# A change to a kernel

A Trainium2 kernel in raw Bass. Each change is traced through the code before it is run; then its result is given, and at the end why.

## The inputs

From the reference program:

~~~python
kernel_name = 'mk_adaln_ffn_d2_seqx_r4_dd6d52'
~~~

The reference program's inputs, by name, type and shape:

~~~text
x: float32 [128, 64, 1024]
cond_128: float32 [128, 128]
fside_S_0: float32 [64]
L0_cond_W0: float32 [128, 128]
L0_cond_b0: float32 [128]
L0_cond_W1: float32 [128, 128]
L0_cond_b1: float32 [128]
L0_cond_W2: float32 [128, 8]
L0_cond_b2: float32 [8]
L0_cond_weight: float32 [8, 64, 64, 1]
L0_cond_bias_k: float32 [8, 64]
L0_ffn_A: float32 [1024, 128]
L0_ffn_B: float32 [1024, 128]
L0_ffn_bias: float32 [1024]
L1_cond_weight: float32 [64, 16, 9]
L1_cond_c_weight: float32 [64, 128]
L1_ffn_W_up: float32 [1024, 1024]
L1_ffn_gate_w: float32 [4, 1024]
L1_ffn_expert_bias: float32 [4]
L1_ffn_lora_A: float32 [4, 8, 1024]
L1_ffn_lora_B: float32 [4, 1024, 8]
~~~

## The kernel

This version passes the check below. Parts that the changes do not touch are left out, as marked.

~~~python
import concourse.bass as bass
from concourse import mybir
from contextlib import ExitStack
NB = 128
C = 64
L = 1024
RK = 128
E = 4
R = 8
NG = 4
NS = 32
NT = 64
WC = 36 + L
CH = [(0, 292), (548, 512), (292, 256)]
OFF = [36, 0, 0]
SL = [(0, 2), (4, 8), (2, 4)]
XR = 6
YR = 3
def adaln_ffn(nc, xT, xP, mlp, wkx, Bd, Ad, biasP, ccT, fsX, Td, Wd, Ld, ebias, out):
    fp32 = mybir.dt.float32
    f32r = mybir.dt.float32r
    ALU = mybir.AluOpType
    ACT = mybir.ActivationFunctionType
    AX = mybir.AxisListType
    agbD = nc.dram_tensor("agb_scratch", (NB, C), fp32, kind="Internal").ap()
    aggD = nc.dram_tensor("agg_scratch", (NB, C, C), fp32, kind="Internal").ap()
    ctx = ExitStack()
    with ctx:
        place = {"": (nc.sbuf_base + 31) // 32 * 32}
        def sb(name, shape, dt=fp32):
            size = 4
            for n in shape[1:]:
                size *= n
            place[name] = place[""]
            place[""] += (size + 31) // 32 * 32
            assert place[""] <= nc.sbuf_usable_end, (name, place[""], nc.sbuf_usable_end)
            return nc.alloc_sbuf_tensor_at(name, shape, dt, offset=place[name])
        def over(name, base, shape, start=0, dt=fp32):
            return nc.alloc_sbuf_tensor_at(name, shape, dt, offset=place[base] + 4 * start)
# ... lines 40 to 42 left out
        Ah = sb("Ah", [128, 8, 128], f32r)
        Al = sb("Al", [128, 8, 128], f32r)
        Ar = over("Ar", "Al", [128, 8, 128])
        Bh = sb("Bh", [128, 8, RK], f32r)
        Bl = sb("Bl", [128, 8, RK], f32r)
        Br = over("Br", "Bl", [128, 8, RK])
        Th = sb("Th", [128, NG, 3, 128], f32r)
        Tl = sb("Tl", [128, NG, 3, 128], f32r)
        Tr = over("Tr", "Tl", [128, NG, 3, 128])
        Ls = sb("Ls", [99, L], f32r)
# ... lines 53 to 55 left out
        cbn = sb("cbn", [128, NS, 2])
        cb3 = sb("cb3", [128, NT, 3])
        gsB = sb("gsB", [128, 36])
        csB = sb("csB", [128, 1])
        fsB = sb("fsB", [128, 2])
# ... lines 61 to 67 left out
        agb = sb("agb", [128, 256])
# ... lines 69 to 71 left out
        x1 = sb("x1", [128, XR, 8, 129])
# ... lines 73 to 88 left out
        O = [ctx.enter_context(nc.psum_tensor(f"O{i}", [128, 512], fp32)) for i in range(3)]
        F = [ctx.enter_context(nc.psum_tensor(f"F{i}", [128, 512], fp32)) for i in range(5)]
# ... lines 91 to 107 left out
        agbs = small[:, 768:832]
        ats = over("ats", "Xh", [128, 24], 1024)
        atsT = over("atsT", "Xh", [24, 128], 1056, f32r)
        wkr = over("wkr", "yh", [24, C * C + C])
        wks = over("wks", "yh", [24, C * C + C], 0, f32r)
        wkh = over("wkh", "Wh", [24, C * C + C], 4 * WC, f32r)
        stage = over("stage", "x1", [128, C * C], 2 * 8 * 129)
        ccX = over("ccX", "yl", [128, 2, 4, 2, 4, 16], 1088)
        onesr = over("onesr", "yl", [128, 128], 2112, f32r)
        Lr = over("Lr", "Xh", [96, L], 1536)
        Xr2 = over("Xr2", "yl", [128, 8, 129], 2240)
        def sem(name):
            return ctx.enter_context(nc.semaphore(name))
        g_con, g_wk, g_cc = (sem(n) for n in ("g_con", "g_wk", "g_cc"))
        d_mlp, d_wk, d_b, d_a, d_bi, d_cc, d_fs, d_t, d_l, d_eb = (
            sem(n) for n in ("d_mlp", "d_wk", "d_b", "d_a", "d_bi", "d_cc", "d_fs", "d_t", "d_l", "d_eb"))
        d_w = [sem(f"d_w{k}") for k in range(8)]
        d_z, d_abw, d_gw, d_ag, d_gg, d_st = (
            sem(n) for n in ("d_z", "d_abw", "d_gw", "d_ag", "d_gg", "d_st"))
        d_x = [sem(f"d_x{j}") for j in range(XR)]
        d_rx = [sem(f"d_rx{q}") for q in range(2)]
        p_mlp, p_ag, p_agb, p_b, p_cb, p_ws = (sem(n) for n in ("p_mlp", "p_ag", "p_agb", "p_b", "p_cb", "p_ws"))
        p_u, p_tu, p_v, p_o, p_p, p_c, p_cc, p_zt, p_dl = (sem(n) for n in ("p_u", "p_tu", "p_v", "p_o", "p_p", "p_c", "p_cc", "p_zt", "p_dl"))
        a_mlp, a_wk, a_b, a_ag, a_a, a_t, a_l, a_w, a_ws = (sem(n) for n in ("a_mlp", "a_wk", "a_b", "a_ag", "a_a", "a_t", "a_l", "a_w", "a_ws"))
        a_txh, a_u, a_tu, a_vh, a_xs, a_bi, a_pc, a_yh, a_zt = (sem(n) for n in ("a_txh", "a_u", "a_tu", "a_vh", "a_xs", "a_bi", "a_pc", "a_yh", "a_zt"))
        v_mlp, v_wk, v_ag, v_agb, v_b, v_cs, v_a, v_t, v_cb, v_l, v_w, v_ws = (
            sem(n) for n in ("v_mlp", "v_wk", "v_ag", "v_agb", "v_b", "v_cs", "v_a", "v_t", "v_cb", "v_l", "v_w", "v_ws"))
        v_txl, v_v, v_vl, v_x1, v_d, v_xs, v_ty, v_yl, v_z, v_f = (sem(n) for n in ("v_txl", "v_v", "v_vl", "v_x1", "v_d", "v_xs", "v_ty", "v_yl", "v_z", "v_f"))
        AGB = (O[0], O[1], O[2], F[0], F[1], F[2], F[3], O[0])
        def wkc(j):
            return slice(1024 * j, 1024 * j + (1024 if j < 3 else 1088))
        def pbank(s, g):
            return O[1] if s == 0 and g % 2 == 1 else F[4]
        def raw(s, q):
            return Xr2 if s == 0 and q == 1 else Xr
        def x1_half(s, i):
            o = x1[:, (2 * s + i // 2) % XR]
            return o[:, 0:4, 1:129] if i % 2 == 0 else o[:, 4:8, 0:128]
        block = ctx.enter_context(nc.Block())
        @block.sync
        def _(sp):
            def load_xT(s):
                if s >= NS:
                    return
                if s > 0:
                    sp.wait_ge(p_u, s)
                sp.dma_start(xTr[:, :, :], xT[s]).then_inc(d_z, 16)
            def load_x(t):
                if t >= NT:
                    return
                if t >= XR:
                    sp.wait_ge(v_f, 3 * (t - XR) + 3)
                sp.dma_start(x1[:, t % XR], xP[t]).then_inc(d_x[t % XR], 16)
            def load_agb(s):
                if s >= NS:
                    return
                sp.wait_ge(v_v, s)
                src = agbD[4 * s:4 * s + 4, :].rearrange("(a b) o -> a (b o)", a=1).broadcast_to([128, 256])
                sp.dma_start(agb[:, :], src).then_inc(d_ag, 16)
            def load_agg(s):
                if s >= NS:
                    return
                sp.wait_ge(p_v, s)
                if s == 1:
                    for b in range(4):
                        h, t = b % 2, b // 2
                        sp.dma_start(agg[64 * h:64 * h + 64, t, 64 * h:64 * h + 64],
                                     stage[4 + b:5 + b, :].rearrange("p (i o) -> p i o", i=C)).then_inc(d_gg, 16)
                    return
                for h in range(2):
                    src = aggD[4 * s + h:4 * s + 4:2, :, :].rearrange("t i o -> i t o")
                    sp.dma_start(agg[64 * h:64 * h + 64, :, 64 * h:64 * h + 64], src).then_inc(d_gg, 16)
            def rx(s, q):
                if s >= NS:
                    return
                sp.wait_ge(v_x1, 4 * s + 2 * q + 2)
                if s > 0:
                    sp.wait_ge(v_xs, 2 * s + q)
                for g in range(2):
                    for b in range(4):
                        p0 = 64 * g + 16 * b
                        sp.dma_start(raw(s, q)[:, 4 * g + b, :], x1[p0:p0 + 16, (2 * s + q) % XR, :, :]).then_inc(d_rx[q], 16)
            def store(t):
                sp.wait_ge(v_f, 3 * t + 3)
                sp.dma_start(out[t], osb[:, :, :]).then_inc(d_st, 16)
            sp.dma_start(pack, mlp).then_inc(d_mlp, 16)
            sp.dma_start(wkr[:, :], wkx).then_inc(d_wk, 16)
            load_xT(0)
            sp.dma_start(Br[:, :, :], Bd).then_inc(d_b, 16)
            sp.dma_start(ccs, ccT).then_inc(d_cc, 16)
            sp.dma_start(fsB[:, :], fsX).then_inc(d_fs, 16)
            sp.dma_start(ebb[:, :], ebias.rearrange("(a n) -> a n", a=1).broadcast_to([128, E])).then_inc(d_eb, 16)
            sp.dma_start(Ar[:, :, :], Ad).then_inc(d_a, 16)
            sp.dma_start(Tr[:, :, 0:2, :], Td).then_inc(d_t, 16)
            sp.dma_start(biasb[:, :], biasP.rearrange("(o n) -> o n", o=1).broadcast_to([128, L])).then_inc(d_bi, 16)
            load_x(0)
            load_x(1)
            for k in range(8):
                sp.dma_start(Wr[:, k, :], Wd[:, k, :]).then_inc(d_w[k], 16)
            sp.dma_start(Lr[:, :], Ld).then_inc(d_l, 16)
            load_xT(1)
            load_agg(1)
            load_agb(1)
            rx(0, 0)
            sp.wait_ge(d_gw, 16)
            sp.wait_ge(d_gg, 128)
            load_x(2)
            load_x(3)
            load_xT(2)
            load_agg(2)
            load_agb(2)
            load_x(4)
            load_x(5)
            rx(1, 0)
            rx(1, 1)
            for it in range(NS):
                load_xT(it + 3)
                load_agg(it + 3)
                load_agb(it + 3)
                rx(it + 2, 0)
                store(2 * it)
                load_x(2 * it + 6)
                rx(it + 2, 1)
                store(2 * it + 1)
                load_x(2 * it + 7)
            sp.wait_ge(d_st, 16 * NT)
        @block.gpsimd
        def _(pool):
# ... lines 236 to 248 left out
            pool.tensor_copy(wkh[:, wkc(1)], wkr[:, wkc(1)]).then_inc(g_wk, 1)
            pool.memset(onesr[:, :].bitcast(fp32), 1.0).then_inc(g_con, 1)
            for i in range(E):
                pool.memset(wts[:, i:i + 1], float(E - i)).then_inc(g_con, 1)
# ... lines 253 to 258 left out
        def _(act):
            def copy(dst, src):
                return act.activation(dst, src, ACT.Copy)
            def txh(s):
                if s >= NS:
                    return
                act.wait_ge(d_z, 16 * (s + 1))
                copy(xTh[:, :, :], xTr[:, :, :]).then_inc(a_txh, 1)
            def ut(s):
                if s >= NS:
                    return
                act.wait_ge(p_u, s + 1)
                if s > 0:
                    act.wait_ge(v_vl, s)
                copy(u[:, :], F[4][:, 0:256]).then_inc(a_u, 1)
            def tuu(s):
                if s >= NS:
                    return
                act.wait_ge(p_tu, s + 1)
                copy(u[:, :], F[4][:, 0:256]).then_inc(a_tu, 1)
            def vhi(s):
                if s >= NS:
                    return
                act.wait_ge(v_v, s + 1)
                copy(vh[:, :, :, :, :].rearrange("p q g b n -> p b (q g) n"),
                     v[:, :].rearrange("p (b g n) -> p b g n", b=4, g=4)).then_inc(a_vh, 1)
            def bias(s):
                if s >= NS:
                    return
                for i in range(4):
                    if s == 0 and i == 0:
                        act.wait_ge(d_bi, 16)
                    if s == 0:
                        act.wait_ge((v_ag, a_ag)[(3 + i) % 2 == 0], (3 + i) // 2 + 1)
                    if s == 1:
                        act.wait_ge(v_ty, i + 1)
                    if s == 2:
                        act.wait_ge(v_x1, 4 + i + 1)
                    if s > 2:
                        act.wait_ge(v_ty, 4 * (s - 2) + i + 1)
                    copy(F[i][:, :], biasb[:, 512 * (i % 2):512 * (i % 2) + 512]).then_inc(a_bi, 1)
            def xs(s, q):
                if s >= NS:
                    return
                act.wait_ge(v_d, 2 * s + q + 1)
                copy(Xh[:, q, 2], raw(s, q)[:, :, 1:128:2])
                copy(Xh[:, q, 0:2], Xd[:, q, 0:2]).then_inc(a_xs, 1)
            def pc(s, g):
                if s >= NS:
                    return
                act.wait_ge(p_p, 4 * s + g + 1)
                if s == 0:
                    act.wait_ge(v_x1, g + 1)
                elif s + 1 < NS:
                    act.wait_ge(v_x1, 4 * (s + 1) + g + 1)
                else:
                    act.wait_ge(v_ty, 4 * (s - 1) + g + 1)
                copy(F[g][:, :].rearrange("p (b e i) -> p b e i", b=4, e=2),
                     pbank(s, g)[:, 0:256].rearrange("p (b i) -> p b i", b=4).unsqueeze(2).broadcast_to([128, 4, 2, 64])).then_inc(a_pc, 1)
            def ys(s, q):
                if s >= NS:
                    return
                t = 2 * s + q
                act.wait_ge(v_ty, 4 * s + 2 * q + 2)
                copy(yh[:, t % YR], yr[:, t % YR]).then_inc(a_yh, 1)
            def zt(t):
                act.wait_ge(p_zt, t + 1)
                copy(zst[:, :], O[2][0:99, 0:128]).then_inc(a_zt, 1)
            def evac(c):
                act.wait_ge(p_ag, c + 1)
                copy(stage[:, 512 * c:512 * c + 512], AGB[c][:, :]).then_inc(a_ag, 1)
            def w(k):
                act.wait_ge(d_w[k], 16)
                copy(Wh[:, k, :], Wr[:, k, :]).then_inc(a_w, 1)
            act.wait_ge(p_mlp, 1)
            act.activation(h1, F[4][:, 0:128], ACT.Gelu, bias=b0s).then_inc(a_mlp, 1)
            act.wait_ge(p_mlp, 2)
            act.activation(h2, F[4][:, 128:256], ACT.Gelu, bias=b1s).then_inc(a_mlp, 1)
            act.wait_ge(v_mlp, 2)
            act.activation(atn, att, ACT.Exp, bias=nmx, accum_out=ssum).then_inc(a_mlp, 1)
            act.wait_ge(d_wk, 16)
            copy(wkh[:, wkc(2)], wkr[:, wkc(2)]).then_inc(a_wk, 1)
            copy(wkh[:, wkc(3)], wkr[:, wkc(3)]).then_inc(a_wk, 1)
            act.wait_ge(d_b, 16)
            copy(Bh[:, :, :], Br[:, :, :]).then_inc(a_b, 1)
            txh(0)
            evac(0)
            evac(2)
            evac(4)
            evac(6)
            act.wait_ge(v_ag, 4)
            act.wait_ge(a_ag, 4)
            act.wait_ge(g_con, 6)
            for b in range(4):
                h, t = b % 2, b // 2
                act.dma_start(agg[64 * h:64 * h + 64, t, 64 * h:64 * h + 64],
                              stage[b:b + 1, :].rearrange("p (i o) -> p i o", i=C)).then_inc(d_gg, 16)
            act.wait_ge(v_agb, 1)
            act.dma_start(agbD, agbs).then_inc(d_abw, 16)
            act.wait_ge(d_a, 16)
            copy(Ah[:, :, :], Ar[:, :, :]).then_inc(a_a, 1)
            w(0)
            act.wait_ge(d_abw, 16)
            act.dma_start(agb[:, :], agbD[0:4, :].rearrange("(a b) o -> a (b o)", a=1).broadcast_to([128, 256])).then_inc(d_ag, 16)
            act.dma_start(aggD.rearrange("n i o -> n (i o)"), stage[:, :]).then_inc(d_gw, 16)
            act.wait_ge(v_t, 1)
            copy(Th[:, :, :, :], Tr[:, :, :, :]).then_inc(a_t, 1)
            w(1)
            ut(0)
            tuu(0)
            bias(0)
            w(2)
            w(3)
            vhi(0)
            act.wait_ge(v_wk, 4)
            for k in range(4, 8):
                w(k)
            act.wait_ge(p_cb, 2)
            act.wait_ge(d_abw, 16)
            act.wait_ge(v_x1, 4)
            for g in range(2):
                for b in range(4):
                    p0 = 64 * g + 16 * b
                    act.dma_start(raw(0, 1)[:, 4 * g + b, :], x1[p0:p0 + 16, 1, :, :]).then_inc(d_rx[1], 16)
            act.wait_ge(d_l, 16)
            copy(Ls[0:96, :], Lr[:, :]).then_inc(a_l, 1)
            txh(1)
            xs(0, 0)
            act.wait_ge(v_l, 1)
            xs(0, 1)
            for c in range(3):
                act.wait_ge(p_ws, c + 1)
                copy(Ls[96:99, 128 * SL[c][0]:128 * SL[c][1]], O[c][96:99, OFF[c]:CH[c][1]]).then_inc(a_ws, 1)
            ut(1)
            tuu(1)
            vhi(1)
            pc(0, 0)
            pc(0, 1)
            pc(0, 2)
            ys(0, 0)
            pc(0, 3)
            ys(0, 1)
            bias(1)
            txh(2)
            xs(1, 0)
            bias(2)
            for it in range(NS):
                ut(it + 2)
                tuu(it + 2)
                vhi(it + 2)
                xs(it + 1, 1)
                zt(2 * it)
                txh(it + 3)
                pc(it + 1, 0)
                pc(it + 1, 1)
                pc(it + 1, 2)
# ... lines 415 to 418 left out
                zt(2 * it + 1)
                bias(it + 3)
        @block.vector
        def _(dve):
            def txl(s, h):
                if s >= NS:
                    return
                dve.wait_ge(a_txh, s + 1)
                part = slice(4 * h, 4 * h + 4)
                dve.tensor_tensor(xTl[:, part, :], xTr[:, part, :], xTh[:, part, :].bitcast(fp32), ALU.subtract).then_inc(v_txl, 1)
            def vv(s):
                if s >= NS:
                    return
                dve.wait_ge(p_v, s + 1)
                dve.wait_ge(d_ag, 16 * (s + 1))
                if s == 0:
                    dve.wait_ge(v_cs, 1)
                else:
                    dve.wait_ge(v_vl, s)
                dve.scalar_tensor_tensor(out=v[:, :], in0=agb[:, :], scalar=csB[:, 0:1], in1=F[4][:, 0:256],
                                         op0=ALU.mult, op1=ALU.add).then_inc(v_v, 1)
            def vlo(s):
                if s >= NS:
                    return
                dve.wait_ge(a_vh, s + 1)
                dve.tensor_tensor(vl[:, :, :, :, :].rearrange("p q g b n -> p b (q g) n"),
                                  v[:, :].rearrange("p (b g n) -> p b g n", b=4, g=4),
                                  vh[:, :, :, :, :].bitcast(fp32).rearrange("p q g b n -> p b (q g) n"),
                                  ALU.subtract).then_inc(v_vl, 1)
            def addx(s, i):
                if s >= NS:
                    return
                if i % 2 == 0:
                    t = 2 * s + i // 2
                    dve.wait_ge(d_x[t % XR], 16 * (t // XR + 1))
                dve.wait_ge(p_o, 4 * s + i + 1)
                dst = x1_half(s, i)
                dve.tensor_tensor(dst, F[i][:, :].rearrange("p (c a) -> p c a", c=4), dst, ALU.add).then_inc(v_x1, 1)
            def xd(s, q):
                if s >= NS:
                    return
                dve.wait_ge(d_rx[q], 128 * (s + 1))
                if s > 0:
                    dve.wait_ge(p_c, 4 * (s - 1) + 2 * q + 2)
                x_ = raw(s, q)
                dve.tensor_tensor(Xd[:, q, 0], x_[:, :, 0:128:2], x_[:, :, 1:128:2], ALU.subtract)
                dve.tensor_tensor(Xd[:, q, 1], x_[:, :, 2:129:2], x_[:, :, 1:128:2], ALU.subtract).then_inc(v_d, 1)
            def xs(s, q):
                if s >= NS:
                    return
                dve.wait_ge(a_xs, 2 * s + q + 1)
                dve.tensor_tensor(Xl[:, q, 2], raw(s, q)[:, :, 1:128:2], Xh[:, q, 2].bitcast(fp32), ALU.subtract)
                dve.tensor_tensor(Xl[:, q, 0:2], Xd[:, q, 0:2], Xh[:, q, 0:2].bitcast(fp32), ALU.subtract).then_inc(v_xs, 1)
            def ty(s, g):
                if s >= NS:
                    return
                t = 2 * s + g // 2
                if g % 2 == 0 and t >= YR:
                    dve.wait_ge(p_cc, 3 * (t - YR) + 3)
                dve.wait_ge(p_c, 4 * s + g + 1)
                dve.transpose(yr[:, t % YR].rearrange("p (k r) (g b n) -> p g b k r n", r=2, g=2, b=4)[:, g % 2],
                              F[g][:, :].rearrange("p (b i) -> p b i", i=32)).then_inc(v_ty, 1)
            def ys(s, q):
                if s >= NS:
                    return
                t = 2 * s + q
                dve.wait_ge(a_yh, t + 1)
                dve.tensor_tensor(yl[:, t % YR], yr[:, t % YR], yh[:, t % YR].bitcast(fp32), ALU.subtract).then_inc(v_yl, 1)
            def zc(t):
                zz = zs[:, 0:96].rearrange("p (t n) -> p t n", t=3)
                dve.wait_ge(p_cc, 3 * t + 1)
                dve.scalar_tensor_tensor(out=zl[:, :], in0=gsB[:, :], scalar=cbn[:, t // 2, t % 2:t % 2 + 1], in1=O[0][:, 0:36],
                                         op0=ALU.mult, op1=ALU.add).then_inc(v_z, 1)
                if t > 0:
                    dve.wait_ge(p_zt, t)
                dve.tensor_copy(zs[:, 96:99].bitcast(f32r), cb3[:, t, :])
                dve.wait_ge(v_z, 8 * t + 1)
                dve.tensor_tensor(lg[:, :], zl[:, 0:4], ebb[:, :], ALU.add).then_inc(v_z, 1)
                dve.wait_ge(v_z, 8 * t + 2)
                dve.reduce_max(mx[:, :], lg[:, :], AX.X).then_inc(v_z, 1)
# ... lines 499 to 508 left out
                dve.wait_ge(v_z, 8 * t + 6)
                dve.tensor_copy(zz[:, 0::2, :].bitcast(f32r), zm[:, :].unsqueeze(1).broadcast_to([128, 2, 32])).then_inc(v_z, 1)
                dve.wait_ge(v_z, 8 * t + 7)
                dve.tensor_tensor(zz[:, 1, :].bitcast(f32r), zm[:, :], zz[:, 0, :], ALU.subtract).then_inc(v_z, 1)
            def f(t, c):
                lo, hi = SL[c]
                xs_ = x1[:, t % XR, lo:hi, 1:129] if c != 1 else x1[:, t % XR, lo:hi, 0:128]
                if c == 0 and t > 0:
                    dve.wait_ge(d_st, 16 * t)
                dve.wait_ge(p_dl, 3 * t + c + 1)
                dve.tensor_tensor(osb[:, lo:hi, :], O[c][:, OFF[c]:CH[c][1]].rearrange("p (c a) -> p c a", c=hi - lo), xs_,
                                  ALU.add).then_inc(v_f, 1)
            def evac(c):
                dve.wait_ge(p_ag, c + 1)
                dve.tensor_copy(stage[:, 512 * c:512 * c + 512], AGB[c][:, :]).then_inc(v_ag, 1)
            def w(k):
                dve.wait_ge(a_w, k + 1)
                dve.tensor_tensor(Wl[:, k, :], Wr[:, k, :], Wh[:, k, :].bitcast(fp32), ALU.subtract).then_inc(v_w, 1)
            dve.wait_ge(p_mlp, 3)
            dve.tensor_tensor(att, F[4][:, 384:392], b2s, ALU.add).then_inc(v_mlp, 1)
            dve.wait_ge(v_mlp, 1)
            dve.tensor_reduce(nmx, att, AX.X, ALU.max, negate=True).then_inc(v_mlp, 1)
            dve.wait_ge(a_mlp, 3)
            dve.reciprocal(rs, ssum).then_inc(v_mlp, 1)
            dve.wait_ge(v_mlp, 3)
            dve.tensor_scalar(att, atn, rs, None, ALU.mult).then_inc(v_mlp, 1)
            dve.wait_ge(v_mlp, 4)
            dve.tensor_copy(ats[:, 16:24].bitcast(f32r), att).then_inc(v_mlp, 1)
            dve.wait_ge(v_mlp, 5)
            dve.tensor_tensor(ats[:, 8:16].bitcast(f32r), ats[:, 16:24], att, ALU.subtract).then_inc(v_mlp, 1)
            dve.tensor_scalar(ats[:, 0:8].bitcast(f32r), ats[:, 16:24], -1.0, None, ALU.mult).then_inc(v_mlp, 1)
            dve.wait_ge(g_con, 5)
            for j in range(4):
                if j < 2:
                    dve.wait_ge(g_wk, j + 1)
                else:
                    dve.wait_ge(a_wk, j - 1)
                dve.scalar_tensor_tensor(out=wks[:, wkc(j)], in0=wkr[:, wkc(j)], scalar=low[0:24, 0:1], in1=wkh[:, wkc(j)].bitcast(fp32),
                                         op0=ALU.mult, op1=ALU.subtract).then_inc(v_wk, 1)
                if j == 0:
                    dve.wait_ge(p_mlp, 4)
                    dve.tensor_copy(atsT[:, :], O[0][0:24, 0:128]).then_inc(v_mlp, 1)
            evac(1)
            dve.wait_ge(a_b, 1)
            dve.tensor_tensor(Bl[:, :, :], Br[:, :, :], Bh[:, :, :].bitcast(fp32), ALU.subtract).then_inc(v_b, 1)
            evac(3)
            evac(5)
            evac(7)
            dve.wait_ge(p_agb, 1)
            dve.tensor_copy(agbs, F[4][:, 256:320]).then_inc(v_agb, 1)
            txl(0, 0)
            txl(0, 1)
            dve.wait_ge(a_a, 1)
            dve.tensor_tensor(Al[:, :, :], Ar[:, :, :], Ah[:, :, :].bitcast(fp32), ALU.subtract).then_inc(v_a, 1)
            dve.wait_ge(d_t, 16)
            dve.tensor_tensor(Tr[:, :, 2, :], Tr[:, :, 0, :], Tr[:, :, 1, :], ALU.add).then_inc(v_t, 1)
            dve.wait_ge(p_b, 1)
            dve.tensor_copy(csB[:, :], O[2][:, 64:65]).then_inc(v_cs, 1)
            w(0)
            dve.wait_ge(a_t, 1)
            dve.tensor_tensor(Tl[:, :, :, :], Tr[:, :, :, :], Th[:, :, :, :].bitcast(fp32), ALU.subtract).then_inc(v_t, 1)
            w(1)
            dve.wait_ge(d_fs, 16)
            dve.wait_ge(p_cb, 2)
            for q in range(2):
                dve.tensor_scalar(cbn[:, :, q], O[2][:, 32 * q:32 * q + 32], fsB[:, q:q + 1], None, ALU.add).then_inc(v_cb, 1)
            cbf = cbn[:, :, :].rearrange("p s q -> p (s q)")
            dve.wait_ge(v_cb, 2)
            dve.tensor_copy(cb3[:, :, 2].bitcast(f32r), cbf).then_inc(v_cb, 1)
            vv(0)
            w(2)
            vlo(0)
            w(3)
            addx(0, 0)
            addx(0, 1)
            addx(0, 2)
            addx(0, 3)
            for k in range(4, 8):
                w(k)
            dve.wait_ge(a_l, 1)
            dve.tensor_tensor(Ls[64:96, :], Lr[64:96, :], Ls[64:96, :].bitcast(fp32), ALU.subtract).then_inc(v_l, 1)
            xd(0, 0)
            xd(0, 1)
            xs(0, 0)
            xs(0, 1)
            txl(1, 0)
            txl(1, 1)
            dve.wait_ge(v_cb, 3)
            dve.tensor_tensor(cb3[:, :, 1].bitcast(f32r), cb3[:, :, 2], cbf, ALU.subtract).then_inc(v_cb, 1)
            dve.tensor_scalar(cb3[:, :, 0].bitcast(f32r), cb3[:, :, 2], -1.0, None, ALU.mult).then_inc(v_cb, 1)
            dve.wait_ge(a_ws, 1)
            dve.tensor_copy(gsB[:, :], O[0][:, 0:36]).then_inc(v_ws, 1)
            for c in range(3):
                lo, hi = 128 * SL[c][0], 128 * SL[c][1]
                dve.wait_ge(a_ws, c + 1)
                dve.scalar_tensor_tensor(out=Ls[96:99, lo:hi], in0=O[c][96:99, OFF[c]:CH[c][1]], scalar=low[96:99, 1:2],
                                         in1=Ls[96:99, lo:hi].bitcast(fp32), op0=ALU.mult, op1=ALU.subtract).then_inc(v_ws, 1)
            vv(1)
            vlo(1)
            ty(0, 0)
            ty(0, 1)
            ys(0, 0)
            ty(0, 2)
            ty(0, 3)
            ys(0, 1)
            for i in range(4):
                addx(1, i)
            xd(1, 0)
            txl(2, 0)
            txl(2, 1)
            xs(1, 0)
            dve.wait_ge(d_eb, 16)
            dve.wait_ge(v_cb, 5)
            for it in range(NS):
                t = 2 * it
                xd(it + 1, 1)
                zc(t)
                vv(it + 2)
                vlo(it + 2)
                xs(it + 1, 1)
                addx(it + 2, 0)
                addx(it + 2, 1)
                f(t, 0)
                addx(it + 2, 2)
                addx(it + 2, 3)
                f(t, 1)
# ... lines 635 to 643 left out
                zc(t + 1)
                xs(it + 2, 0)
                ys(it + 1, 1)
                f(t + 1, 0)
                f(t + 1, 1)
                f(t + 1, 2)
        @block.tensor
        def _(pe):
            def unit_u(s):
                if s >= NS:
                    return
                pe.wait_ge(v_txl, 2 * s + 2)
                if s == 0:
                    pe.wait_ge(v_b, 1)
                    pe.wait_ge(v_agb, 1)
                else:
                    pe.wait_ge(v_v, s)
                if s > 1:
                    pe.wait_ge(a_pc, 4 * (s - 1))
                for c in range(8):
                    pe.matmul(F[4][:, 0:256], Bh[:, c, :], xTh[:, c, :], start=c == 0, stop=False)
                    pe.matmul(F[4][:, 0:256], Bh[:, c, :], xTl[:, c, :], start=False, stop=False)
                    last = pe.matmul(F[4][:, 0:256], Bl[:, c, :], xTh[:, c, :], start=False, stop=c == 7)
                last.then_inc(p_u, 1)
            def unit_tu(s):
                if s >= NS:
                    return
                pe.wait_ge(a_u, s + 1)
                pe.transpose(F[4][:, 0:128], u[:, 0:128], ident[:, :])
                pe.transpose(F[4][:, 128:256], u[:, 128:256], ident[:, :]).then_inc(p_tu, 1)
            def unit_v(s):
                if s >= NS:
                    return
                pe.wait_ge(a_tu, s + 1)
                pe.wait_ge(d_gg, 32 * s + 64 + 32 * min(s, 1))
                pe.matmul(F[4][:, 0:128], u[:, 0:128], agg[:, 0, :], start=True, stop=True)
                pe.matmul(F[4][:, 128:256], u[:, 128:256], agg[:, 1, :], start=True, stop=True).then_inc(p_v, 1)
            def unit_o(s, i):
                if s >= NS:
                    return
                q, h = i // 2, i % 2
                if i == 0:
                    pe.wait_ge(v_vl, s + 1)
                if s == 0 and i == 0:
                    pe.wait_ge(v_a, 1)
                pe.wait_ge(a_bi, 4 * s + i + 1)
                for n_, (w, m) in enumerate(((vh, Ah), (vh, Al), (vl, Ah))):
                    last = pe.matmul(F[i][:, :], w[:, q].rearrange("p g b n -> p (g b n)"),
                                     m[:, 4 * h:4 * h + 4, :].rearrange("p c a -> p (c a)"), start=False, stop=n_ == 2,
                                     skip_group_check=True)
                last.then_inc(p_o, 1)
            def unit_p(s, g):
                if s >= NS:
                    return
                if g % 2 == 0:
                    pe.wait_ge(v_xs, 2 * s + g // 2 + 1)
                if s == 0 and g == 0:
                    pe.wait_ge(v_t, 2)
                if g == 0:
                    pe.wait_ge(v_v, min(s + 2, NS))
                elif s > 0:
                    pe.wait_ge(a_pc, 4 * s + g)
                elif g > 1:
                    pe.wait_ge(a_pc, g - 1)
                b0 = 4 * (g % 2)
                for n_, (w, m) in enumerate(((Th, Xh), (Tl, Xh), (Th, Xl))):
                    last = pe.matmul(pbank(s, g)[:, 0:256], w[:, g, 2, :], m[:, g // 2, 2, b0:b0 + 4, :].rearrange("p b i -> p (b i)"),
                                     start=n_ == 0, stop=n_ == 2)
                last.then_inc(p_p, 1)
            def unit_c(s, g):
                if s >= NS:
                    return
                pe.wait_ge(a_pc, 4 * s + g + 1)
                b0 = 4 * (g % 2)
                dst = F[g][:, :].rearrange("p (b e i) -> p e b i", b=4, e=2)
                for e in range(2):
                    for n_, (w, m) in enumerate(((Th, Xh), (Tl, Xh), (Th, Xl))):
                        last = pe.matmul(dst[:, e], w[:, g, e, :], m[:, g // 2, e, b0:b0 + 4, :],
                                         start=False, stop=n_ == 2, skip_group_check=True)
                last.then_inc(p_c, 1)
            def step_c(t, c, k):
                c0, w_ = CH[c]
# ... lines 726 to 736 left out
                if k == 7:
                    last.then_inc(p_cc, 1)
            def unit_zt(t):
                pe.wait_ge(v_z, 8 * t + 8)
                if t > 0:
                    pe.wait_ge(v_f, 3 * t)
                else:
                    pe.wait_ge(v_ws, 4)
                pe.transpose(O[2][0:99, 0:128], zs[:, :], ident[:, :]).then_inc(p_zt, 1)
            def unit_dl(t, c):
                if c == 0:
                    pe.wait_ge(a_zt, t + 1)
                if t == 0 and c == 0:
                    pe.wait_ge(v_l, 1)
                    pe.wait_ge(v_ws, 4)
                pe.matmul(O[c][:, OFF[c]:CH[c][1]], zst[:, :], Ls[:, 128 * SL[c][0]:128 * SL[c][1]], start=False, stop=True,
                          skip_group_check=True).then_inc(p_dl, 1)
            def agg_(c):
                pe.wait_ge(v_wk, c // 2 + 1)
                if c == 0:
                    pe.wait_ge(v_mlp, 8)
                if c == 7:
                    pe.wait_ge(a_ag, 1)
                pe.matmul(AGB[c][:, :], atsT[:, :], wks[:, 512 * c:512 * c + 512], start=True, stop=True).then_inc(p_ag, 1)
            def wsum(c):
                c0, w_ = CH[c]
                for k in range(8):
                    if c == 0:
                        pe.wait_ge(v_w, k + 1)
                    pe.matmul(O[c][:, 0:w_], onesr[:, :], Wh[:, k, c0:c0 + w_], start=k == 0, stop=False)
                    last = pe.matmul(O[c][:, 0:w_], onesr[:, :], Wl[:, k, c0:c0 + w_], start=False, stop=k == 7)
                last.then_inc(p_ws, 1)
            pe.wait_ge(d_mlp, 16)
            pe.matmul(F[4][:, 0:128], W0s, condT, start=True, stop=True).then_inc(p_mlp, 1)
            pe.wait_ge(a_mlp, 1)
            pe.matmul(F[4][:, 128:256], W1s, h1, start=True, stop=True).then_inc(p_mlp, 1)
            pe.wait_ge(a_mlp, 2)
            pe.matmul(F[4][:, 384:392], h2, W2s, start=True, stop=True).then_inc(p_mlp, 1)
            pe.wait_ge(g_con, 3)
            pe.wait_ge(v_mlp, 7)
            pe.transpose(O[0][0:24, 0:128], ats[:, :], ident[:, :]).then_inc(p_mlp, 1)
            for c in range(8):
                agg_(c)
            pe.matmul(F[4][:, 256:320], atsT[:, :], wks[:, 4096:4160], start=True, stop=True).then_inc(p_agb, 1)
            pe.wait_ge(a_ag, 2)
            pe.wait_ge(v_b, 1)
            pe.wait_ge(g_con, 7)
            for c in range(8):
                pe.matmul(O[2][:, 64:66], Bh[:, c, :], onesr[:, 0:2], start=c == 0, stop=False)
                last = pe.matmul(O[2][:, 64:66], Bl[:, c, :], onesr[:, 0:2], start=False, stop=c == 7)
            last.then_inc(p_b, 1)
            unit_u(0)
            unit_tu(0)
            pe.wait_ge(g_cc, 5)
            pe.wait_ge(v_cs, 1)
            for q in range(2):
                for b in range(4):
                    last = pe.matmul(O[2][:, 32 * q:32 * q + 32], ccX[:, q, b].rearrange("p g b n -> p (g b n)"),
                                     condT[:, b:128:4], start=b == 0, stop=b == 3)
                last.then_inc(p_cb, 1)
            unit_v(0)
            for i in range(4):
                unit_o(0, i)
            wsum(0)
            wsum(1)
            wsum(2)
            unit_u(1)
            unit_tu(1)
            unit_v(1)
            pe.wait_ge(v_ws, 3)
            unit_p(0, 0)
            unit_p(0, 1)
            unit_c(0, 0)
            unit_p(0, 2)
            unit_c(0, 1)
            unit_p(0, 3)
            unit_c(0, 2)
            unit_c(0, 3)
            for i in range(4):
                unit_o(1, i)
            for it in range(NS):
# ... lines 818 to 840 left out
_INS = ['x', 'cond_128', 'fside_S_0', 'L0_cond_W0', 'L0_cond_b0', 'L0_cond_W1', 'L0_cond_b1', 'L0_cond_W2', 'L0_cond_b2',
# ... lines 842 to 872 left out
def kernel(**inputs):
# ... lines 874 to 879 left out
    for name, a in laid_out(_np, *[_np.asarray(inputs[n]) for n in _INS]).items():
        a = _np.ascontiguousarray(a)
        arrays[f"in_{name}_dram"] = a
        args.append(nc.dram_tensor(f"in_{name}_dram", a.shape, _mybir.dt.from_np(a.dtype), kind="ExternalInput").ap())
    o = nc.dram_tensor("out_0_dram", (NT, 128, 8, 128), _mybir.dt.float32, kind="ExternalOutput").ap()
# ... lines 885 to 890 left out
~~~

## The check

Each version is built for the chip and then run in the instruction-level simulator with its race detector on. The run must end, and the outputs must be finite and agree with the reference within bounds. A version can fail by a data race, a semaphore race, a deadlock, NaN or inf, wrong values, a read of memory that it has not written, or a refusal by the build. The simulator fills memory that was never written with NaN and refuses most reads of bytes that still belong to an earlier tile.

## Change 1, to the kernel above

~~~diff
--- before.py
+++ after.py
@@ -126,7 +126,7 @@
             sem(n) for n in ("d_z", "d_abw", "d_gw", "d_ag", "d_gg", "d_st"))
         d_x = [sem(f"d_x{j}") for j in range(XR)]
         d_rx = [sem(f"d_rx{q}") for q in range(2)]
-        p_mlp, p_ag, p_agb, p_b, p_cb, p_ws = (sem(n) for n in ("p_mlp", "p_ag", "p_agb", "p_b", "p_cb", "p_ws"))
+        p_mlp, p_ag, p_agb, p_cb, p_ws = (sem(n) for n in ("p_mlp", "p_ag", "p_agb", "p_cb", "p_ws"))
         p_u, p_tu, p_v, p_o, p_p, p_c, p_cc, p_zt, p_dl = (sem(n) for n in ("p_u", "p_tu", "p_v", "p_o", "p_p", "p_c", "p_cc", "p_zt", "p_dl"))
         a_mlp, a_wk, a_b, a_ag, a_a, a_t, a_l, a_w, a_ws = (sem(n) for n in ("a_mlp", "a_wk", "a_b", "a_ag", "a_a", "a_t", "a_l", "a_w", "a_ws"))
         a_txh, a_u, a_tu, a_vh, a_xs, a_bi, a_pc, a_yh, a_zt = (sem(n) for n in ("a_txh", "a_u", "a_tu", "a_vh", "a_xs", "a_bi", "a_pc", "a_yh", "a_zt"))
@@ -162,6 +162,8 @@
                 if s >= NS:
                     return
                 sp.wait_ge(v_v, s)
+                if s == 1:
+                    sp.wait_ge(d_abw, 16)
                 src = agbD[4 * s:4 * s + 4, :].rearrange("(a b) o -> a (b o)", a=1).broadcast_to([128, 256])
                 sp.dma_start(agb[:, :], src).then_inc(d_ag, 16)
             def load_agg(s):
@@ -209,11 +211,12 @@
             load_agg(1)
             load_agb(1)
             rx(0, 0)
+            rx(0, 1)
+            load_xT(2)
             sp.wait_ge(d_gw, 16)
             sp.wait_ge(d_gg, 128)
             load_x(2)
             load_x(3)
-            load_xT(2)
             load_agg(2)
             load_agb(2)
             load_x(4)
@@ -289,7 +292,10 @@
                     if s == 0 and i == 0:
                         act.wait_ge(d_bi, 16)
                     if s == 0:
-                        act.wait_ge((v_ag, a_ag)[(3 + i) % 2 == 0], (3 + i) // 2 + 1)
+                        if i == 0:
+                            act.wait_ge(v_ag, 2)
+                        else:
+                            act.wait_ge(a_ag, i + 2)
                     if s == 1:
                         act.wait_ge(v_ty, i + 1)
                     if s == 2:
@@ -342,64 +348,56 @@
             act.wait_ge(d_b, 16)
             copy(Bh[:, :, :], Br[:, :, :]).then_inc(a_b, 1)
             txh(0)
-            evac(0)
-            evac(2)
-            evac(4)
-            evac(6)
-            act.wait_ge(v_ag, 4)
-            act.wait_ge(a_ag, 4)
+            for c in (0, 2, 4, 5, 6, 7):
+                evac(c)
+            act.wait_ge(v_ag, 2)
+            act.wait_ge(a_ag, 6)
             act.wait_ge(g_con, 6)
             for b in range(4):
                 h, t = b % 2, b // 2
                 act.dma_start(agg[64 * h:64 * h + 64, t, 64 * h:64 * h + 64],
                               stage[b:b + 1, :].rearrange("p (i o) -> p i o", i=C)).then_inc(d_gg, 16)
+            act.wait_ge(d_a, 16)
+            copy(Ah[:, :, :], Ar[:, :, :]).then_inc(a_a, 1)
+            bias(0)
+            ut(0)
             act.wait_ge(v_agb, 1)
             act.dma_start(agbD, agbs).then_inc(d_abw, 16)
-            act.wait_ge(d_a, 16)
-            copy(Ah[:, :, :], Ar[:, :, :]).then_inc(a_a, 1)
+            tuu(0)
             w(0)
-            act.wait_ge(d_abw, 16)
-            act.dma_start(agb[:, :], agbD[0:4, :].rearrange("(a b) o -> a (b o)", a=1).broadcast_to([128, 256])).then_inc(d_ag, 16)
+            vhi(0)
             act.dma_start(aggD.rearrange("n i o -> n (i o)"), stage[:, :]).then_inc(d_gw, 16)
             act.wait_ge(v_t, 1)
             copy(Th[:, :, :, :], Tr[:, :, :, :]).then_inc(a_t, 1)
-            w(1)
-            ut(0)
-            tuu(0)
-            bias(0)
-            w(2)
-            w(3)
-            vhi(0)
+            for k in range(1, 4):
+                w(k)
             act.wait_ge(v_wk, 4)
-            for k in range(4, 8):
-                w(k)
+            w(4)
+            w(5)
+            txh(1)
+            w(6)
+            w(7)
+            act.wait_ge(d_l, 16)
+            copy(Ls[0:96, :], Lr[:, :]).then_inc(a_l, 1)
             act.wait_ge(p_cb, 2)
             act.wait_ge(d_abw, 16)
-            act.wait_ge(v_x1, 4)
-            for g in range(2):
-                for b in range(4):
-                    p0 = 64 * g + 16 * b
-                    act.dma_start(raw(0, 1)[:, 4 * g + b, :], x1[p0:p0 + 16, 1, :, :]).then_inc(d_rx[1], 16)
-            act.wait_ge(d_l, 16)
-            copy(Ls[0:96, :], Lr[:, :]).then_inc(a_l, 1)
-            txh(1)
             xs(0, 0)
+            ut(1)
+            tuu(1)
+            vhi(1)
             act.wait_ge(v_l, 1)
             xs(0, 1)
             for c in range(3):
                 act.wait_ge(p_ws, c + 1)
                 copy(Ls[96:99, 128 * SL[c][0]:128 * SL[c][1]], O[c][96:99, OFF[c]:CH[c][1]]).then_inc(a_ws, 1)
-            ut(1)
-            tuu(1)
-            vhi(1)
             pc(0, 0)
             pc(0, 1)
             pc(0, 2)
             ys(0, 0)
             pc(0, 3)
+            txh(2)
             ys(0, 1)
             bias(1)
-            txh(2)
             xs(1, 0)
             bias(2)
             for it in range(NS):
@@ -430,7 +428,8 @@
                 if s >= NS:
                     return
                 dve.wait_ge(p_v, s + 1)
-                dve.wait_ge(d_ag, 16 * (s + 1))
+                if s > 0:
+                    dve.wait_ge(d_ag, 16 * s)
                 if s == 0:
                     dve.wait_ge(v_cs, 1)
                 else:
@@ -552,50 +551,52 @@
             dve.wait_ge(a_b, 1)
             dve.tensor_tensor(Bl[:, :, :], Br[:, :, :], Bh[:, :, :].bitcast(fp32), ALU.subtract).then_inc(v_b, 1)
             evac(3)
-            evac(5)
-            evac(7)
-            dve.wait_ge(p_agb, 1)
-            dve.tensor_copy(agbs, F[4][:, 256:320]).then_inc(v_agb, 1)
             txl(0, 0)
             txl(0, 1)
+            dve.wait_ge(p_agb, 2)
+            dve.tensor_copy(agbs, O[1][:, 0:64]).then_inc(v_agb, 1)
+            dve.tensor_copy(agb[:, :], F[4][:, 256:512]).then_inc(v_agb, 1)
+            dve.wait_ge(d_t, 16)
+            dve.tensor_tensor(Tr[:, :, 2, :], Tr[:, :, 0, :], Tr[:, :, 1, :], ALU.add).then_inc(v_t, 1)
+            dve.wait_ge(d_fs, 16)
+            dve.wait_ge(p_cb, 2)
+            dve.tensor_copy(csB[:, :], O[2][:, 64:65]).then_inc(v_cs, 1)
+            for q in range(2):
+                dve.tensor_scalar(cbn[:, :, q], O[2][:, 32 * q:32 * q + 32], fsB[:, q:q + 1], None, ALU.add).then_inc(v_cb, 1)
             dve.wait_ge(a_a, 1)
             dve.tensor_tensor(Al[:, :, :], Ar[:, :, :], Ah[:, :, :].bitcast(fp32), ALU.subtract).then_inc(v_a, 1)
-            dve.wait_ge(d_t, 16)
-            dve.tensor_tensor(Tr[:, :, 2, :], Tr[:, :, 0, :], Tr[:, :, 1, :], ALU.add).then_inc(v_t, 1)
-            dve.wait_ge(p_b, 1)
-            dve.tensor_copy(csB[:, :], O[2][:, 64:65]).then_inc(v_cs, 1)
-            w(0)
-            dve.wait_ge(a_t, 1)
-            dve.tensor_tensor(Tl[:, :, :, :], Tr[:, :, :, :], Th[:, :, :, :].bitcast(fp32), ALU.subtract).then_inc(v_t, 1)
-            w(1)
-            dve.wait_ge(d_fs, 16)
-            dve.wait_ge(p_cb, 2)
-            for q in range(2):
-                dve.tensor_scalar(cbn[:, :, q], O[2][:, 32 * q:32 * q + 32], fsB[:, q:q + 1], None, ALU.add).then_inc(v_cb, 1)
             cbf = cbn[:, :, :].rearrange("p s q -> p (s q)")
             dve.wait_ge(v_cb, 2)
             dve.tensor_copy(cb3[:, :, 2].bitcast(f32r), cbf).then_inc(v_cb, 1)
+            w(0)
             vv(0)
-            w(2)
-            vlo(0)
-            w(3)
-            addx(0, 0)
-            addx(0, 1)
-            addx(0, 2)
-            addx(0, 3)
-            for k in range(4, 8):
-                w(k)
-            dve.wait_ge(a_l, 1)
-            dve.tensor_tensor(Ls[64:96, :], Lr[64:96, :], Ls[64:96, :].bitcast(fp32), ALU.subtract).then_inc(v_l, 1)
-            xd(0, 0)
-            xd(0, 1)
-            xs(0, 0)
-            xs(0, 1)
-            txl(1, 0)
-            txl(1, 1)
             dve.wait_ge(v_cb, 3)
             dve.tensor_tensor(cb3[:, :, 1].bitcast(f32r), cb3[:, :, 2], cbf, ALU.subtract).then_inc(v_cb, 1)
             dve.tensor_scalar(cb3[:, :, 0].bitcast(f32r), cb3[:, :, 2], -1.0, None, ALU.mult).then_inc(v_cb, 1)
+            vlo(0)
+            dve.wait_ge(a_t, 1)
+            dve.tensor_tensor(Tl[:, :, :, :], Tr[:, :, :, :], Th[:, :, :, :].bitcast(fp32), ALU.subtract).then_inc(v_t, 1)
+            addx(0, 0)
+            addx(0, 1)
+            w(1)
+            addx(0, 2)
+            addx(0, 3)
+            w(2)
+            w(3)
+            w(4)
+            w(5)
+            txl(1, 0)
+            txl(1, 1)
+            w(6)
+            w(7)
+            xd(0, 0)
+            dve.wait_ge(a_l, 1)
+            dve.tensor_tensor(Ls[64:96, :], Lr[64:96, :], Ls[64:96, :].bitcast(fp32), ALU.subtract).then_inc(v_l, 1)
+            xs(0, 0)
+            vv(1)
+            vlo(1)
+            xd(0, 1)
+            xs(0, 1)
             dve.wait_ge(a_ws, 1)
             dve.tensor_copy(gsB[:, :], O[0][:, 0:36]).then_inc(v_ws, 1)
             for c in range(3):
@@ -603,19 +604,17 @@
                 dve.wait_ge(a_ws, c + 1)
                 dve.scalar_tensor_tensor(out=Ls[96:99, lo:hi], in0=O[c][96:99, OFF[c]:CH[c][1]], scalar=low[96:99, 1:2],
                                          in1=Ls[96:99, lo:hi].bitcast(fp32), op0=ALU.mult, op1=ALU.subtract).then_inc(v_ws, 1)
-            vv(1)
-            vlo(1)
             ty(0, 0)
             ty(0, 1)
             ys(0, 0)
             ty(0, 2)
             ty(0, 3)
+            txl(2, 0)
+            txl(2, 1)
             ys(0, 1)
             for i in range(4):
                 addx(1, i)
             xd(1, 0)
-            txl(2, 0)
-            txl(2, 1)
             xs(1, 0)
             dve.wait_ge(d_eb, 16)
             dve.wait_ge(v_cb, 5)
@@ -655,7 +654,7 @@
                 pe.wait_ge(v_txl, 2 * s + 2)
                 if s == 0:
                     pe.wait_ge(v_b, 1)
-                    pe.wait_ge(v_agb, 1)
+                    pe.wait_ge(v_agb, 2)
                 else:
                     pe.wait_ge(v_v, s)
                 if s > 1:
@@ -777,32 +776,35 @@
             pe.transpose(O[0][0:24, 0:128], ats[:, :], ident[:, :]).then_inc(p_mlp, 1)
             for c in range(8):
                 agg_(c)
-            pe.matmul(F[4][:, 256:320], atsT[:, :], wks[:, 4096:4160], start=True, stop=True).then_inc(p_agb, 1)
+            pe.wait_ge(v_ag, 1)
+            pe.matmul(O[1][:, 0:64], atsT[:, :], wks[:, 4096:4160], start=True, stop=True).then_inc(p_agb, 1)
+            for b in range(4):
+                last = pe.matmul(F[4][:, 256 + 64 * b:320 + 64 * b], atsT[:, b:b + 1].broadcast_to([24, 128]), wks[:, 4096:4160],
+                                 start=True, stop=True)
+            last.then_inc(p_agb, 1)
             pe.wait_ge(a_ag, 2)
             pe.wait_ge(v_b, 1)
             pe.wait_ge(g_con, 7)
             for c in range(8):
                 pe.matmul(O[2][:, 64:66], Bh[:, c, :], onesr[:, 0:2], start=c == 0, stop=False)
-                last = pe.matmul(O[2][:, 64:66], Bl[:, c, :], onesr[:, 0:2], start=False, stop=c == 7)
-            last.then_inc(p_b, 1)
-            unit_u(0)
-            unit_tu(0)
+                pe.matmul(O[2][:, 64:66], Bl[:, c, :], onesr[:, 0:2], start=False, stop=c == 7)
             pe.wait_ge(g_cc, 5)
-            pe.wait_ge(v_cs, 1)
             for q in range(2):
                 for b in range(4):
                     last = pe.matmul(O[2][:, 32 * q:32 * q + 32], ccX[:, q, b].rearrange("p g b n -> p (g b n)"),
                                      condT[:, b:128:4], start=b == 0, stop=b == 3)
                 last.then_inc(p_cb, 1)
+            unit_u(0)
+            unit_tu(0)
             unit_v(0)
             for i in range(4):
                 unit_o(0, i)
+            unit_u(1)
+            unit_tu(1)
+            unit_v(1)
             wsum(0)
             wsum(1)
             wsum(2)
-            unit_u(1)
-            unit_tu(1)
-            unit_v(1)
             pe.wait_ge(v_ws, 3)
             unit_p(0, 0)
             unit_p(0, 1)
~~~

### Trace

1. The diff in order:
 - `p_b` is dropped.
 - `load_agb(1)` gains `d_abw`.
 - SP takes over `rx(0, 1)` and issues `load_xT(2)` earlier.
 - `bias(0)` gets new evacuation counts.
 - ACT evacuates 0,2,4,5,6,7. It hoists `Ah`, `bias(0)`, `ut(0)`, drops its `agb` and `raw(0,1)` DMAs, and reorders `w`, `Ls`, `txh`, `ut/tuu/vhi(1)`.
 - `vv` counts `d_ag` from s=1.
 - DVE evacuates 1,3, reads `agbs` from O[1] and `agb` from F[4][:,256:512], reads `csB` after `p_cb`, and is reordered.
 - `unit_u(0)` waits `v_agb` 2.
 - PE writes O[1][:,0:64] and four 64-column blocks of F[4], and runs unit_u/tu/v(1) before `wsum`.

2. Evacuation counts. ACT gives a_ag 1..6 for c=0,2,4,5,6,7 and DVE gives v_ag 1,2 for c=1,3. F[0] holds c=3, so v_ag 2 is right. F[1], F[2], F[3] hold c=4,5,6, which are a_ag 3,4,5, equal to `i + 2` for i=1,2,3. `agg_(7)` reuses O[0] after a_ag 1 (c=0). The writes to O[2] wait a_ag 2 (c=2). `stage` is complete at v_ag 2 and a_ag 6, both awaited before its DMAs. All agree.

3. New PSUM targets. Is O[1] still being read by `evac(1)`? `pe.wait_ge(v_ag, 1)` closes that. F[4] columns 384:392 were read by the `att` add, and PE has already waited v_mlp 8. The four single matmuls with start=True clear bits but not data, as the Trainium skill's PSUM page states, and none of them accumulates later. `unit_u(0)` waits v_agb 2, so neither O[1] nor bank F[4] is written under DVE's two copies.

4. Value of `agb`. The old load put `agbs[b, o]` at column 64b+o on every partition. The new stationary operand repeats column b of `atsT` 128 times, so each output row is sum_k atsT[k,b]*wks[k,4096+o], the same number. Shapes are K=24, M=128, N=64. The repeated column is a zero step in a free dimension, with partitions still from dim 0. The Trainium skill names no bar to it for this dtype; a small doubt about the build remains. `wks[4096:4160]` is in chunk 3, and `agg_(6)` waited v_wk 4.

5. Same-engine read of `agb` in `vv(0)`: is it ordered after the DVE copy? DVE waits p_v 1; PE reaches it through `unit_u(0)`, which waited v_agb 2. Closed. `vv(1)` waits d_ag 16, raised by `load_agb(1)`; `load_agb(2)` can raise it only after v_v 2. For s=31 the wait is 496, from 31 loads.

6. O[2]. Column 64 is finished before the q groups start, which clear bits only. `csB` is read after p_cb 2, and its data survives. Next `wsum(2)` writes O[2]: `wsum(0)` waits v_w 8, and the DVE instructions leading there come after its wait on v_cb 2. `csB` is read before them on the same in-order engine. `vv(0)` waits v_cs 1.

7. DRAM scratch. `agbD` is written after v_agb 1 and read by SP only after d_abw 16. `aggD` is read by `load_agg(2)` after d_gw 16. `load_x(2)`, which overwrites `stage`, still waits d_gw 16 and d_gg 128 (64 from ACT plus 64 from `load_agg(1)`).

8. `rx(0, 1)` on SP. The old block waited p_cb 2, d_abw and v_x1 4. Now `rx` waits v_x1 4. That implies p_o 4, and PE issued the `ccX` groups before it, so p_cb 2 is implied. d_abw was awaited two calls earlier on SP in `load_agb(1)`. `Xr2` starts at 2240 in `yl`, after `onesr` (2112..2240) and `ccX` (1088..2112). d_rx[1] receives 8×16=128 as before. Its tail may leave `yl`, whose declaration is left out. DVE's old reads of `Wr` for k=4..7 were unordered with this DMA, so that part of `Wr` cannot lie there if the earlier version was free of races.

9. Overlays in `Xh`. `ats` and `atsT` are at 1024..1184 and `Lr` at 1536..2560. `xs(0,0)` writes only q=0 (0..1536), after p_cb 2 and d_abw 16. The q=1 half waits v_l 1. Could the earlier `Ls[0:96]` copy hit `small`, still read by the `agbD` DMA? The declaration of `small` is left out. `Ls` has its own `sb` allocation, and the d_abw wait sits before the `Xh` write, which fits `small` lying below `ats`. This stays a small doubt.

10. `xT` buffers. `load_xT(1)` waits p_u 1 and `load_xT(2)` waits p_u 2. `txh(1)`/`txh(2)` wait d_z 32/48, so `xTh` and `xTl` are free. `unit_u(1)` waits v_v 1, so F[4] has been read. `vh` and `vl` are rewritten only after v_v 2, hence after p_v 2, which PE raises after unit_o(0,*) in program order.

11. Deadlock, first stretch:
 - DVE's `p_agb` 2 needs only evac(1) and earlier work.
 - PE then needs g_cc 5 (the pool lines are left out), and `unit_u(0)` needs v_txl 2, already past.
 - ACT `ut(0)`, `tuu(0)`, then `unit_v(0)` with d_gg 64, then `vv(0)`, `vhi(0)`, `vlo(0)` follow.
 - `unit_o` has v_a 1 and a_bi 4.

12. Deadlock, second stretch:
 - PE `unit_u(1)` needs v_txl 4, from DVE after `w(5)`. ACT `txh(1)` is right after its own `w(5)`.
 - PE `unit_tu(1)` needs a_u 2. ACT gets there after `xs(0,0)`, which needs `xd(0,0)` and `rx(0,0)` (v_x1 2). None needs unit_tu(1).
 - `vv(1)` follows DVE `xs(0,0)`. `vhi(1)` precedes ACT `xs(0,1)`, and `vlo(1)` precedes DVE `xd(0,1)`. These fit.
 - SP waits v_x1 4, p_u 2, d_gw 16, d_gg 128, each reached above.

13. Joining the loop. `pc(0,3)` needs p_p 4. `txh(2)` comes after it, so unit_c(0,3), `ty(0,3)` and then `txl(2)` (a_txh 3) can run. `ys(0,1)` follows on both engines. PE waits v_ws 3 before `unit_p(0,1)` writes O[1]; v_ws 3 is the c=1 read. `unit_p(0,0)` waits v_v 2 for F[4]. Closed.

14. No fault was found. The riskiest accesses are the new matmuls into F[4][:,256:512] and O[1], closed by `pe.wait_ge(v_agb, 2)` and `pe.wait_ge(v_ag, 1)`, and SP's `rx(0, 1)`, closed by its own wait for v_x1 4. Residual doubt lies in the unseen declarations and the zero-step stationary operand. The forecast is a pass.

Verdict before the run: it passes the check (chance of passing: 86 in 100).

### Result

The version passed the check. It also gave the right result on a Trainium2 chip.

## Why change 1 passed

A near version failed with a data race:

~~~text
PsumBankConflict: PSUM bank conflict (core 0): PE WRITE(F4) and the earlier DVE READ(F4) both use PSUM bank 7, partitions 0-31, and nothing orders them: the earlier instruction is DVE instruction #19 and engine PE is only synchronized with DVE instructions through #18.
Prior Instruction I-2750 : DVE TensorCopy out=[dt.float32@agb_77_set:[[256, 128], [1, 256]]] in=[dt.float32@F4_set+256:[[512, 128], [1, 256]]]  update:S[v_agb]++1
[cut]
~~~

From that version to this one:

~~~diff
--- before.py
+++ after.py
@@ -655,5 +655,5 @@
                 if s == 0:
                     pe.wait_ge(v_b, 1)
-                    pe.wait_ge(v_agb, 1)
+                    pe.wait_ge(v_agb, 2)
                 else:
                     pe.wait_ge(v_v, s)
~~~

The easiest place to break is bank F[4]. PE writes `F[4][:, 256 + 64 * b:320 + 64 * b]`, DVE copies columns 256:512 into `agb`, and PE's `unit_u(0)` then writes `F[4][:, 0:256]`. The columns are disjoint but the bank is the same. The Trainium skill's PSUM page decides it: two engines must be kept apart by bank × quadrant, not by address.

DVE now raises `v_agb` twice, first after the `agbs` copy from O[1], then after the `agb` copy from F[4]. Only a count of 2 covers the F[4] read, and `pe.wait_ge(v_agb, 2)` asks for it. The wait on `v_txl` is met by earlier DVE work, and `v_b` is earlier still, so neither orders that copy.

The near version differs only by asking for 1. Its message names the `agb` TensorCopy from `F4_set+256` as DVE #19, with PE synchronized only through #18, and PE's write to F4 unordered with it. In the kernel before the change, one copy, `agbs` from `F[4][:, 256:320]`, raised `v_agb` once, so a wait for 1 was enough.

O[1] is protected by `pe.wait_ge(v_ag, 1)` before its new matmul; a version without that wait is not run.

The trace in hindsight. The forecast was right. Step 3 decided it, with the `v_agb` 2 wait that the near version lacks. The result settles step 4's doubt: the build accepts the zero-step stationary operand and its values are right, in the simulator and on the chip. Steps 8 and 9 rested on the left-out declarations of `yl`, `Xh` and `small`, and step 8 inferred the place of `Wr` from the earlier version's freedom from races. Step 11 relied on left-out pool lines for `g_cc`. The simulator's pass finds no race in those places.

To carry over. When a change adds a second evacuation that raises the same semaphore, check that every later PE write to that PSUM bank comes behind a wait that covers the copy that reads the bank, even where the columns are disjoint.
